# A change to a kernel

A Trainium2 kernel in raw Bass. Each change is traced through the code before it is run; then its result is given, and at the end why.

## The inputs

From the reference program:

~~~python
kernel_name = 'mk_perceiver_d1_seqx_r8_d2a0ea'
~~~

The reference program's inputs, by name, type and shape:

~~~text
x: float32 [128, 32, 128]
ctx_768: float32 [128, 257, 96]
L0_xattn_Wq: float32 [128, 1024]
L0_xattn_Wk: float32 [96, 1024]
L0_xattn_Wv: float32 [96, 1024]
L0_xattn_Wo: float32 [1024, 128]
L0_xattn_bo: float32 [128]
L0_attn_mix_k: float32 [1, 1, 128]
L0_attn_mix_v: float32 [1, 1, 128]
L0_attn_mix_r: float32 [1, 1, 128]
L0_attn_W_key: float32 [128, 128]
L0_attn_W_value: float32 [128, 128]
L0_attn_W_receptance: float32 [128, 128]
L0_attn_W_output: float32 [128, 128]
L0_attn_time_decay: float32 [16]
L0_attn_time_first: float32 [16]
L0_ffn_Wr: float32 [8, 128]
L0_ffn_br: float32 [8]
L0_ffn_W1: float32 [8, 512, 128]
L0_ffn_b1: float32 [8, 512]
L0_ffn_W2: float32 [8, 128, 512]
L0_ffn_b2: float32 [8, 128]
~~~

## The kernel

This version passes the check below. Parts that the changes do not touch are left out, as marked.

~~~python
from contextlib import ExitStack
import concourse.bass as bass
from concourse import mybir
ALU = mybir.AluOpType
ACT = mybir.ActivationFunctionType
AX = mybir.AxisListType
F32 = mybir.dt.float32
F16 = mybir.dt.float16
I32 = mybir.dt.int32
U32 = mybir.dt.uint32
P = 128
EPS = 1e-5
FMAX = 3.4028234663852886e38
def wait(eng, sem, value):
    if isinstance(value, int) and value <= 0:
        return
    eng.wait_ge(sem, value)
class Chain:
    def __init__(self, eng, sem):
        self.eng, self.sem, self.base, self.count = eng, sem, 0, 0
    def at(self, base):
        self.base, self.count = base, 0
    def link(self, ins):
        self.count += 1
        ins.then_inc(self.sem, 1)
        self.eng.wait_ge(self.sem, self.base + self.count)
    def mark(self, ins):
        self.count += 1
        ins.then_inc(self.sem, 1)
def perceiver_layer_kernel(nc, x, ctx, Wq, Wk, Wv, Wo, bo, mix_k, mix_v, mix_r, W_key, W_value,
                           W_rec, W_out, decay, first, Wr, br, W1, b1, W2, b2, out):
    B, N, C = x.shape
    _, M, CC = ctx.shape
    HD = Wq.shape[1]
    H = 16
    D = HD // H
    SCALE = float(D) ** -0.5
    TOK = B * N
    G = TOK // P
    GB = P // N
    QT = H * N // P
    Q = H * N
    MC = M // P
    LAST = M - 1
    assert M == MC * P + 1 and Q == 512
    NP2 = 2
    CH = 8
    CT = G // CH
    SEQ = CT * GB
    T = CT * P
    E = Wr.shape[0]
    FF = W1.shape[1]
    FC = FF // P
    HS = C // H
    R3 = 3
    MG = 2
    MS = MG * GB
    MT = MG * P
    MCH = G // MG
    LR = R3 * QT
    RW = C + 3
    NT = G + E
    UN = 4
    NV = UN + 3
    NK = NT // UN + 2
    FAR = 1 << 20
    top = ExitStack()
    def sb(name, shape, dt=F32):
        return top.enter_context(nc.sbuf_tensor(name, shape, dt))
    def sem(name):
        return top.enter_context(nc.semaphore(name))
    with top:
        bank = [top.enter_context(nc.psum_tensor(f"bank{i}", [P, 512], F32)) for i in range(8)]
        R = sb("R", [P, G, RW])
        X = R[:, :, 0:C]
# ... lines 76 to 96 left out
        xT33 = sb("xT33", [P, MS, N + 1])
        dx = sb("dx", [P, MT])
        mdx = sb("mdx", [P, 2, MT])
        xm = sb("xm", [P, 2, MT])
# ... lines 101 to 104 left out
        ekv = sb("ekv", [P, MT])
# ... lines 106 to 109 left out
        sst = sb("sst", [P, 2, MT])
        num = sb("num", [P, MT])
# ... lines 112 to 119 left out
        mix = sb("mix", [P, 3])
        omm = sb("omm", [P, 1])
        dcy = sb("dcy", [P, 2])
        nlw = sb("nlw", [P, 2])
# ... lines 124 to 158 left out
        s_cT = sem("s_cT")
        s_q = sem("s_q")
        s_qh = sem("s_qh")
        s_ql = sem("s_ql")
# ... lines 163 to 170 left out
        s_L12 = sem("s_L12")
# ... lines 172 to 176 left out
        s_Ol = sem("s_Ol")
# ... lines 178 to 185 left out
        s_m = {n: sem("m_" + n) for n in ("w", "zero", "stat", "mv", "rs", "rs2", "xd", "xn", "xT", "xc", "k", "v", "r", "ek", "er", "er1", "sum",
                                          "esum", "dx", "mdx", "xm", "ekv", "fab", "cs", "st", "scl", "sst", "dn", "num", "dm",
                                          "rec", "o", "y", "res", "stat3")}
# ... lines 189 to 210 left out
        def asb(name, shape, dt=F32):
            return arena.enter_context(nc.sbuf_tensor(name, shape, dt))
# ... lines 213 to 227 left out
        Z = asb("Z", [P, NP2, GB, QT, CC], F16)
        MP = M + 1
# ... lines 230 to 244 left out
        wq_r = warena.enter_context(nc.sbuf_tensor("wq_r", [P, HD], F32))
        wk_r = warena.enter_context(nc.sbuf_tensor("wk_r", [CC, HD], F32))
        wv_r = warena.enter_context(nc.sbuf_tensor("wv_r", [CC, HD], F32))
        wo_r = warena.enter_context(nc.sbuf_tensor("wo_r", [P, H // 2, C], F32))
        wqT = warena.enter_context(nc.sbuf_tensor("wqT", [P, H // 2, P], F32))
        wkT = warena.enter_context(nc.sbuf_tensor("wkT", [P, H // 2, CC], F32))
        wvT = warena.enter_context(nc.sbuf_tensor("wvT", [P, H // 2, CC], F32))
# ... lines 252 to 254 left out
        def lsb(name, shape, dt=F32):
            return late.enter_context(nc.sbuf_tensor(name, shape, dt))
# ... lines 257 to 283 left out
        before = lsb("before", [P, G, E])
# ... lines 285 to 308 left out
        zdram = nc.dram_tensor("last_rows", [R3, B, CC], F16, kind="Internal").ap()
        SB = (0, 1, 2, 0)
        xt_dram = x.rearrange("(g b) n c -> (b n) g c", b=GB)
        out_rows = out.rearrange("b n c -> (b n) c")
        sorted_rows = nc.dram_tensor("sorted_rows", [NT * P, RW], F32, kind="Internal").ap()
        ctx_main = ctx[:, 0:MC * P, :].rearrange("b (p s) c -> p b s c", s=MC)
        col = lambda a: a.rearrange("a b c -> c (a b)")
        def heads(buf, k):
            return buf[:, :, :].rearrange("p (q two) c -> p two q c", two=2)[:, k % 2, 4 * (k // 2):4 * (k // 2) + 4, :]
        def where(it, j):
            return 8 * it + j, 2 * it + j // GB, j % GB, (j // GB) % NP2
        def pe_ctxT(n, s8, s4):
            wait(nc.tensor, s_clo, n + 1)
            wait(nc.tensor, s_cT, n)
            wait(nc.tensor, s_L12, n - 2)
            for half, src in enumerate((chi, clo)):
                for c in range(MC):
                    last = nc.tensor.transpose(bankh[7][0:CC, (half * MC + c) * P:(half * MC + c + 1) * P],
                                               src[:, s8, c, :], ident[:, :])
            last.then_inc(s_ctxT, 1)
        def pe_scores(n, par, b, s4, tiles):
            wait(nc.tensor, s_cT, n + 1)
            wait(nc.tensor, s_lcol, n + 1)
            for t in tiles:
                wait(nc.tensor, s_exp, QT * n + 1 if t == 3 else QT * (n - 1) + (t or 3) + 1)
                for k, (w, c) in enumerate(((qh, 0), (qh, 1), (ql, 0))):
                    last = nc.tensor.matmul(bank[SB[t]][:, 0:M], w[:, par, b, t * P:(t + 1) * P],
                                            cT[:, s4, c, 0:M], start=(k == 0), stop=(k == 2))
                last.then_inc(s_S, 1)
        QB = (0, 1, 6, 0)
        def pe_q(k, c, tok, b=3, free=None):
            wait(nc.tensor, s_ql, k if free is None else free)
            for hh in range(QT):
                h = QT * c + hh
                for k, (w, a) in enumerate(((Ahi, x1h), (Ahi, x1l), (Alo, x1h))):
                    last = nc.tensor.matmul(bank[b][0:CC, hh * P:(hh + 1) * P], w[:, h, :], a[:, tok],
                                            start=(k == 0), stop=(k == 2))
            last.then_inc(s_q, 1)
        def pe_pv(n, par, s8, gp, b, pairs):
            wait(nc.tensor, s_Ol, n)
            k = 0
            for w, p, s in ((chi, Th, s_Th), (clo, Th, None), (chi, Tl, s_Tl)):
                for c in range(MC):
# ... lines 352 to 354 left out
                    k += 1
            wait(nc.tensor, s_L12, n + 1)
            if b == 0:
                wait(nc.tensor, s_z[gp], 16 * QT * pairs)
            for t in range(QT):
                last = nc.tensor.matmul(bank[6][0:CC, t * P:(t + 1) * P], Z[:, gp, b, t, :], L12[:, par, :],
                                        start=False, stop=(t == QT - 1))
            last.then_inc(s_PV, 1)
        def pe_y(n, part, par):
            wait(nc.tensor, s_res, n - 5)
            for h in range(part * QT, part * QT + QT):
                for k, (o, w) in enumerate(((Oh, Bhi), (Oh, Blo), (Ol, Bhi))):
                    last = nc.tensor.matmul(bank[7][:, 512 - C:512], o[:, par, h, :], w[:, h, :],
                                            start=(h == part * QT and k == 0), stop=(h == part * QT + QT - 1 and k == 2))
            last.then_inc(s_y, 1)
        def pe_probsT(n, par, c):
            wait(nc.tensor, s_Tl, MC * (n - 1) + c + 1)
            for t in range(QT):
                last = nc.tensor.transpose(bank[4 + c][:, t * P:(t + 1) * P], Pn[:, par, t, c * P:(c + 1) * P],
                                           identf[:, :])
            last.then_inc(s_T, 1)
        def exists(n, last=B):
            return not isinstance(n, int) or 0 <= n < last
        def pe_step(it, j):
            n, g, jj, gp = where(it, j)
            if exists(n + 2):
                if exists(n - 6):
                    wait(nc.tensor, s_res, n - 5)
                pe_ctxT(n + 2, (j + 2) % NC8, (j + 2) % 4)
            if exists(n + 1):
                if (j + 1) % GB == 0:
                    wait(nc.tensor, s_ql, n + 5)
                pe_scores(n + 1, ((j + 1) // GB) % NP2, (j + 1) % GB, (j + 1) % 4, (0, 1, 2))
            if exists(n + 5):
                pe_mix_free(it, j)
                pe_q(n + 5, (j + 1) % GB, bass.ds(P * (g + 1 + (jj + 1) // GB), P))
            if exists(n - 5):
                if exists(n + 2):
                    wait(nc.tensor, s_cT, n + 3)
                else:
                    wait(nc.tensor, s_L12, min(n, B))
                if jj == 1:
                    wait(nc.tensor, s_Ol, GB * g)
                pe_y(n, (jj + 3) % GB, gp if jj == 0 else 1 - gp)
            if exists(n + 1):
                pe_scores(n + 1, ((j + 1) // GB) % NP2, (j + 1) % GB, (j + 1) % 4, (3,))
            if exists(n - 1):
                pe_pv(n - 1, (j - 1) % NP2, (j - 1) % NC8, ((j - 1) // GB) % NP2, (j - 1) % GB,
                      it + 1 + (j - 1) // NC8)
            if exists(n + 2):
                wait(nc.tensor, s_cT, n + 3)
            else:
                wait(nc.tensor, s_L12, min(n, B))
            if exists(n):
                wait(nc.tensor, s_elo, n + 1)
                nc.tensor.transpose(bankh[7][:, 0:P], e12p[:, n_par(j), :], ident[:, :]).then_inc(s_left, 1)
                wait(nc.tensor, s_pn, n + 1)
                pe_probsT(n, n_par(j), 0)
            pe_mix(it, j, n)
            if exists(n):
                pe_probsT(n, n_par(j), 1)
        def chunk(it, back):
            c = it - back
            return c if exists(c, MCH) else None
        def pe_mix_free(it, j):
            if j == 0 and chunk(it, 2) is not None:
                wait(nc.tensor, s_m["xc"], it - 1)
            if j == 1 and chunk(it, 2) is not None:
                wait(nc.tensor, s_m["ek"], it - 1)
            if j == 5 and chunk(it, 3) is not None:
                wait(nc.tensor, s_m["res"], it - 2)
            if j == 2 and chunk(it, 2) is not None:
                wait(nc.tensor, s_m["esum"], it - 1)
            if j == 3 and chunk(it, 2) is not None:
                wait(nc.tensor, s_m["ekv"], it - 1)
            if j == 4 and chunk(it, 2) is not None:
                wait(nc.tensor, s_m["er"], it - 1)
        def pe_mix_bank(it, j, n):
            if exists(n + 5):
                wait(nc.tensor, s_ql, n + 6)
            else:
                wait(nc.tensor, s_ql, B)
                pe_mix_free(it, j)
        def pe_mix(it, j, n):
# ... lines 439 to 449 left out
                nc.tensor.matmul(bank[3][:, 0:MT], wka[:, :], xT33[:, :, 1:N + 1], start=True, stop=False)
                nc.tensor.matmul(bank[3][:, 0:MT], wkb[:, :], xT33[:, :, 0:N], start=False, stop=True)\
                    .then_inc(s_m["k"], 1)
            if j == 4 and chunk(it, 3) is not None:
                c = it - 3
                pe_mix_bank(it, j, n)
                wait(nc.tensor, s_m["o"], c + 1)
# ... lines 457 to 460 left out
            if j == 1 and chunk(it, 2) is not None:
                c = it - 2
                pe_mix_bank(it, j, n)
                wait(nc.tensor, s_m["ek"], c + 1)
                nc.tensor.matmul(bank[3][:, 0:MT], blk[:, :], ek[:, :], start=True, stop=True).then_inc(s_m["sum"], 1)
            if j == 2 and chunk(it, 2) is not None:
                c = it - 2
                pe_mix_bank(it, j, n)
                wait(nc.tensor, s_m["xm"], 2 * c + 1)
                nc.tensor.matmul(bank[3][:, 0:MT], w2T[:, 1, :], xm[:, 0, :], start=True, stop=True).then_inc(s_m["v"], 1)
            if j == 3 and chunk(it, 2) is not None:
                c = it - 2
                pe_mix_bank(it, j, n)
                wait(nc.tensor, s_m["xm"], 2 * c + 2)
                nc.tensor.matmul(bank[3][:, 0:MT], w2T[:, 2, :], xm[:, 1, :], start=True, stop=True).then_inc(s_m["r"], 1)
        def n_par(j):
            return j % NP2
        def act_step(it, j):
            n, g, jj, gp = where(it, j)
            if exists(n - 1):
                wait(nc.scalar, s_PV, n - 2)
                for c in range(MC):
                    wait(nc.scalar, s_T, MC * (n - 1) + c + 1)
                    nc.scalar.activation(Th[:, n_par(j - 1), c, :], bank[4 + c][:, :], ACT.Copy).then_inc(s_Th, 1)
            if exists(n + 2):
                act_cT(n + 2, (j + 2) % 4)
            for t in range(QT):
                if exists(n + 1):
                    if t == 0:
                        wait(nc.scalar, s_elo, n)
                    wait(nc.scalar, s_nmax, QT * (n + 1) + t + 1)
# ... lines 492 to 496 left out
            if exists(n - 1):
# ... lines 498 to 500 left out
                nc.scalar.activation(Oh[:, ((j - 1) // GB) % NP2, :, ((j - 1) % GB) * N:((j - 1) % GB + 1) * N],
                                     bank[6][0:CC, :].rearrange("p (h t) -> p h t", h=H), ACT.Copy).then_inc(s_Oh, 1)
            act_mix(it, j)
        def act_cT(n, s4):
            wait(nc.scalar, s_ctxT, n + 1)
            nc.scalar.activation(cT[:, s4, :, 0:MC * P], bankh[7][0:CC, 0:2 * MC * P].rearrange("p (s m) -> p s m", s=2),
                                 ACT.Copy).then_inc(s_cT, 1)
        def act_mix(it, j):
            if j == -1 and chunk(it, 2) is not None:
                c = it - 2
                wait(nc.scalar, s_m["k"], c)
                wait(nc.scalar, s_m["xm"], 2 * c)
                wait(nc.scalar, s_m["xT"], c + 1)
                nc.scalar.activation(xT33[:, :, 1:N + 1], time(bank[3][:, 0:MT]), ACT.Copy).then_inc(s_m["xc"], 1)
            if j == 0 and chunk(it, 2) is not None:
                c = it - 2
                wait(nc.scalar, s_m["ekv"], c)
                wait(nc.scalar, s_m["k"], c + 1)
                nc.scalar.activation(ek[:, :], bank[3][:, 0:MT], ACT.Exp).then_inc(s_m["ek"], 1)
                wait(nc.scalar, s_m["xm"], 2 * c)
                wait(nc.scalar, s_m["dx"], c + 1)
                for k in range(2):
                    last = nc.scalar.activation(mdx[:, k, :], dx[:, :], ACT.Copy, scale=mix[:, 1 + k:2 + k])
                last.then_inc(s_m["mdx"], 1)
            if j == 1 and chunk(it, 2) is not None:
                c = it - 2
                wait(nc.scalar, s_m["dn"], c)
                wait(nc.scalar, s_m["fab"], 2 * c)
                wait(nc.scalar, s_m["sum"], c + 1)
                nc.scalar.activation(esum[:, :], bank[3][:, 0:MT], ACT.Copy).then_inc(s_m["esum"], 1)
            if j == 3 and chunk(it, 2) is not None:
                c = it - 2
                wait(nc.scalar, s_m["er1"], c)
                wait(nc.scalar, s_m["r"], c + 1)
                nc.scalar.activation(er[:, :], bank[3][:, 0:MT], ACT.Exp, scale=-1.0).then_inc(s_m["er"], 1)
                wait(nc.scalar, s_m["dm"], c)
                wait(nc.scalar, s_m["er"], c + 1)
                nc.scalar.activation(er1[:, :], er[:, :], ACT.Copy, bias=1.0).then_inc(s_m["er1"], 1)
        def q_view(buf, par, c):
            return buf[:, par, :, c * P:(c + 1) * P].rearrange("p b (h t) -> p h b t", h=QT)
        def act_q(k, par, c, b=3):
            wait(nc.scalar, s_q, k + 1)
            wait(nc.scalar, s_S, QT * (k - c) - QT * GB)
            nc.scalar.activation(q_view(qh, par, c), bank[b][0:CC, :].rearrange("p (h b t) -> p h b t", h=QT, b=GB),
                                 ACT.Copy).then_inc(s_qh, 1)
        def dve_q(k, par, c, b=3):
            wait(nc.vector, s_qh, k + 1)
            nc.vector.tensor_tensor(q_view(ql, par, c), bank[b][0:CC, :].rearrange("p (h b t) -> p h b t", h=QT, b=GB),
                                    q_view(qh, par, c), ALU.subtract).then_inc(s_ql, 1)
        def dve_step(it, j):
            n, g, jj, gp = where(it, j)
            for kind, t in (("max", 0), ("max", 1), ("low", 0), ("max", 2), ("low", 1), ("max", 3)):
                if kind == "low" and exists(n - 1):
                    if t == 1:
                        dve_stat_waits(it, j, n, g, jj)
                    wait(nc.vector, s_Th, MC * (n - 1) + t + 1)
                    nc.vector.tensor_tensor(Tl[:, n_par(j - 1), t, :], bank[4 + t][:, :], Th[:, n_par(j - 1), t, :],
                                            ALU.subtract).then_inc(s_Tl, 1)
                if t == 3:
                    if not exists(n - 1):
                        dve_stat_waits(it, j, n, g, jj)
                    dve_stat(it, j, g, jj, gp)
                    dve_mix_a(it, j)
                if kind == "max" and exists(n + 1):
                    wait(nc.vector, s_S, QT * (n + 1) + t + 1)
                    nc.vector.tensor_reduce(nmax[:, n_par(j + 1), t:t + 1], bank[SB[t]][:, 0:M], AX.X, ALU.max,
                                            negate=True).then_inc(s_nmax, 1)
            if jj == 1 and exists(g - 2, G):
                wait(nc.vector, s_m["stat"], g - 1)
            if exists(n + 5):
                dve_q(n + 5, (gp + 1 + (jj + 1) // GB) % NP2, (j + 1) % GB)
            if jj == 1 and exists(g - 2, G):
                nc.vector.bn_aggr(mv[:, gp, :], stats2[:, gp, :]).then_inc(s_m["mv"], 1)
            dve_mix_b(it, j)
            if exists(n + 1):
                wait(nc.vector, s_exp, QT * (n + 2))
                wait(nc.vector, s_pn, n)
                nc.vector.reciprocal(rsum[:, n_par(j + 1), :], sums[:, n_par(j + 1), :]).then_inc(s_rs, 1)
            if exists(n):
                wait(nc.vector, s_left, n + 1)
                wait(nc.vector, s_PV, n - 1)
                nc.vector.tensor_copy(L12[:, n_par(j), :], bankh[7][:, 0:P]).then_inc(s_L12, 1)
            if exists(n - 5):
                wait(nc.vector, s_y, n - 4)
                tile = X[:, bass.ds(g - (2 if jj == 0 else 1), 1), :].rearrange("p o c -> p (o c)")
                nc.vector.tensor_tensor(tile, tile, bank[7][:, 512 - C:512], ALU.add).then_inc(s_res, 1)
            if exists(n - 1):
                wait(nc.vector, s_Oh, n)
                sl = (slice(None), ((j - 1) // GB) % NP2, slice(None), slice(((j - 1) % GB) * N, ((j - 1) % GB + 1) * N))
                nc.vector.tensor_tensor(Ol[sl], bank[6][0:CC, :].rearrange("p (h t) -> p h t", h=H), Oh[sl],
                                        ALU.subtract).then_inc(s_Ol, 1)
            dve_mix_end(it, j)
        def dve_stat_waits(it, j, n, g, jj):
            if jj == 1 and exists(g - 2, G):
                wait(nc.vector, s_res, GB * (g - 1))
                wait(nc.vector, s_m["mv"], g - 3)
                wait(nc.vector, s_m["xd"], it - 1)
            if j == 5 and chunk(it, 3) is not None:
                wait(nc.vector, s_m["res"], it - 2)
        def dve_stat(it, j, g, jj, gp):
            if jj == 1 and exists(g - 2, G):
                nc.vector.bn_stats(stats2[:, gp, :],
                                   X[:, bass.ds(g - 2, 1), :].rearrange("p o c -> p (o c)")).then_inc(s_m["stat"], 1)
            if j == 5 and chunk(it, 3) is not None:
                c = it - 3
                for t in range(MG):
                    nc.vector.bn_stats(stats[:, bass.ds(MG * c + t, 1), :].rearrange("p o s -> p (o s)"),
                                       X[:, bass.ds(MG * c + t, 1), :].rearrange("p o c -> p (o c)")).then_inc(s_m["stat3"], 1)
        def dve_scans(c, k, half):
            wait(nc.vector, s_m["st"], 2 * c - 1 + k)
            wait(nc.vector, s_m["fab"], 2 * c + 1 + k)
            for b in range(half * MS // 2, (half + 1) * MS // 2):
                last = nc.vector.tensor_tensor_scan(cs[:, 1 - k, b, 1:N + 1], onesn[:, :],
                                                    fab[:, 1 - k, b * N:(b + 1) * N], 0.0, ALU.mult, ALU.add)
            last.then_inc(s_m["cs"], 1)
        def dve_state(c, k):
            wait(nc.vector, s_m["sst"], 2 * c)
            wait(nc.vector, s_m["st"], 2 * c + 1 + k)
            nc.vector.tensor_scalar(scl[:, 1 - k, :], sraw[:, 1 - k, :], -FMAX, FMAX, ALU.max, ALU.min)\
                .then_inc(s_m["scl"], 1)
            wait(nc.vector, s_m["scl"], 2 * c + 1 + k)
            nc.vector.scalar_tensor_tensor(sst[:, 1 - k, :], sraw[:, 1 - k, :], FMAX, scl[:, 1 - k, :],
                                           ALU.is_le, ALU.mult).then_inc(s_m["sst"], 1)
        def dve_mix_a(it, j):
            if j in (3, 4) and chunk(it, 2) is not None:
                dve_scans(it - 2, j - 3, 0)
            if j in (5, 6) and chunk(it, 2) is not None:
                dve_state(it - 2, j - 5)
        def dve_mix_b(it, j):
            if j in (3, 4) and chunk(it, 2) is not None:
                dve_scans(it - 2, j - 3, 1)
            if j == 5 and chunk(it, 2) is not None:
                c = it - 2
                wait(nc.vector, s_m["dm"], c)
                wait(nc.vector, s_m["esum"], c + 1)
                wait(nc.vector, s_m["sst"], 2 * c + 1)
                nc.vector.scalar_tensor_tensor(den[:, :], esum[:, :], nlw[:, 1:2], sst[:, 1, :], ALU.mult, ALU.add)\
                    .then_inc(s_m["dn"], 1)
                wait(nc.vector, s_m["rec"], c)
                wait(nc.vector, s_m["er1"], c + 1)
                wait(nc.vector, s_m["dn"], c + 1)
                nc.vector.scalar_tensor_tensor(denm[:, :], den[:, :], 1e-6, er1[:, :], ALU.max, ALU.mult)\
                    .then_inc(s_m["dm"], 1)
            if j == 6 and chunk(it, 2) is not None:
                c = it - 2
                wait(nc.vector, s_m["o"], c)
                wait(nc.vector, s_m["sst"], 2 * c + 2)
                nc.vector.scalar_tensor_tensor(num[:, :], ekv[:, :], nlw[:, 1:2], sst[:, 0, :], ALU.mult, ALU.add)\
                    .then_inc(s_m["num"], 1)
            if j == -1 and chunk(it, 3) is not None:
                c = it - 3
                wait(nc.vector, s_m["o"], c)
                wait(nc.vector, s_m["dm"], c + 1)
                nc.vector.reciprocal(rec[:, :], denm[:, :]).then_inc(s_m["rec"], 1)
        def dve_mix_end(it, j):
            if j == 4 and chunk(it, 3) is not None:
                c = it - 3
                wait(nc.vector, s_m["y"], c + 1)
                xc = X[:, bass.ds(MG * c, MG), :]
                nc.vector.tensor_tensor(xc, xc, bank[3][:, 0:MT].rearrange("p (t c) -> p t c", t=MG), ALU.add)\
                    .then_inc(s_m["res"], 1)
            if j == 2 and chunk(it, 2) is not None:
                c = it - 2
                wait(nc.vector, s_m["fab"], 2 * c)
                wait(nc.vector, s_m["num"], c)
                wait(nc.vector, s_m["ek"], c + 1)
                wait(nc.vector, s_m["v"], c + 1)
                nc.vector.tensor_tensor(ekv[:, :], ek[:, :], bank[3][:, 0:MT], ALU.mult).then_inc(s_m["ekv"], 1)
        def dve_cT(n, s4):
            wait(nc.vector, s_ctxT, n + 1)
            nc.vector.tensor_copy(cT[:, s4, :, 0:MC * P], bankh[7][0:CC, 0:2 * MC * P].rearrange("p (s m) -> p s m", s=2))\
                .then_inc(s_cT, 1)
        def pool_prep(n, s8, par, b):
            wait(nc.gpsimd, s_PV, n - 7)
            nc.gpsimd.tensor_tensor(chi[:, s8, :, :], raw[:, par, b, :, :],
                                    one[:, 0:1].unsqueeze(2).broadcast_to([P, MC, CC]), ALU.mult)\
                .then_inc(s_chi, 1)
            wait(nc.gpsimd, s_chi, n + 1)
            nc.gpsimd.tensor_tensor(clo[:, s8, :, :], raw[:, par, b, :, :], chi[:, s8, :, :], ALU.subtract)\
                .then_inc(s_clo, 1)
        def pool_last(n, s4):
            wait(nc.gpsimd, s_S, QT * (n - 3))
            nc.gpsimd.tensor_copy(cT[:, s4, :, MC * P:M], c256T[:, :, bass.ds(n, 1)]).then_inc(s_lcol, 1)
        def pool_step(it, j):
            n, g, jj, gp = where(it, j)
            if exists(n + 1):
# ... lines 687 to 696 left out
                nc.gpsimd.tensor_tensor(e12[:, 0:R3:2, :], lastcol.unsqueeze(1).broadcast_to([P, 2, QT]),
                                        one[:, 0:1].unsqueeze(2).broadcast_to([P, 2, QT]), ALU.mult).then_inc(s_ehi, 1)
                wait(nc.gpsimd, s_ehi, n + 2)
                nc.gpsimd.tensor_tensor(e12[:, 1, :], lastcol, e12[:, 0, :], ALU.subtract).then_inc(s_elo, 1)
# ... lines 701 to 706 left out
        def pool_mix(it, j):
            if j == 5 and chunk(it, 1) is not None:
# ... lines 709 to 711 left out
                wait(nc.gpsimd, s_m["xn"], c)
                nc.gpsimd.tensor_tensor(vep[:, :], mv[:, :, 1], consts[:, 0, :], ALU.add).then_inc(s_m["rs"], 1)
                wait(nc.gpsimd, s_m["rs"], r + 1)
                nc.gpsimd.tensor_tensor(rs0[:, :], vep[:, :], consts[:, 1, :], ALU.pow).then_inc(s_m["rs"], 1)
# ... lines 716 to 720 left out
                wait(nc.gpsimd, s_m["rs"], r + 5)
                nc.gpsimd.tensor_tensor(rsc[:, :], rsv[:, :], consts[:, 2, :], ALU.add).then_inc(s_m["rs"], 1)
                wait(nc.gpsimd, s_m["rs"], r + 6)
                wait(nc.gpsimd, s_m["xT"], c)
                nc.gpsimd.tensor_tensor(rst2[:, :], rs0[:, :], rsc[:, :], ALU.mult).then_inc(s_m["rs2"], 1)
            if j == 6 and chunk(it, 1) is not None:
                c = it - 1
                nc.gpsimd.tensor_tensor(xd[:, :, :], X[:, bass.ds(MG * c, MG), :],
                                        mv[:, :, 0:1].broadcast_to([P, MG, C]), ALU.subtract).then_inc(s_m["xd"], 1)
                wait(nc.gpsimd, s_m["rs2"], c + 1)
                wait(nc.gpsimd, s_m["xd"], c + 1)
                nc.gpsimd.tensor_tensor(xn2[:, :, :], xd[:, :, :], rst2[:, :].unsqueeze(2).broadcast_to([P, MG, C]),
                                        ALU.mult).then_inc(s_m["xn"], 1)
            if j == -1 and chunk(it, 2) is not None:
                c = it - 2
                wait(nc.gpsimd, s_m["mdx"], c)
                wait(nc.gpsimd, s_m["xc"], c + 1)
                nc.gpsimd.tensor_tensor(time(dx[:, :]), xT33[:, :, 1:N + 1], xT33[:, :, 0:N], ALU.subtract)\
                    .then_inc(s_m["dx"], 1)
            if j == -1 and chunk(it, 3) is not None:
                c = it - 3
                wait(nc.gpsimd, s_m["y"], c)
                wait(nc.gpsimd, s_m["num"], c + 1)
                wait(nc.gpsimd, s_m["rec"], c + 1)
                nc.gpsimd.tensor_tensor(oT[:, :], num[:, :], rec[:, :], ALU.mult).then_inc(s_m["o"], 1)
            if j == 0 and chunk(it, 2) is not None:
                c = it - 2
                wait(nc.gpsimd, s_m["v"], c)
                wait(nc.gpsimd, s_m["r"], c)
                wait(nc.gpsimd, s_m["mdx"], c + 1)
                for k in range(2):
                    nc.gpsimd.tensor_tensor(time(xm[:, k, :]), time(mdx[:, k, :]), xT33[:, :, 0:N], ALU.add)\
                        .then_inc(s_m["xm"], 1)
            if j == 1 and chunk(it, 2) is not None:
                c = it - 2
                wait(nc.gpsimd, s_m["cs"], 4 * c)
# ... lines 757 to 759 left out
            if j == 2 and chunk(it, 2) is not None:
                c = it - 2
                wait(nc.gpsimd, s_m["ekv"], c + 1)
                nc.gpsimd.tensor_tensor(time(fab[:, 0, :]), time(ekv[:, :]), over_seqs(iap[:, 1:N + 1]), ALU.mult)\
                    .then_inc(s_m["fab"], 1)
            if j in (3, 4) and chunk(it, 2) is not None:
                c, k = it - 2, 4 - j
                wait(nc.gpsimd, s_m["sst"], 2 * c)
                wait(nc.gpsimd, s_m["cs"], 4 * c + 2 * (j - 2))
                nc.gpsimd.tensor_tensor(time(sraw[:, k, :]), cs[:, k, :, 0:N], over_seqs(apw[:, 0:N]), ALU.mult)\
                    .then_inc(s_m["st"], 1)
        LIT = B // 8
        def pipeline(eng, step):
            for i in range(4):
                for j in range(-1, 7):
                    step(i, j)
            with eng.Fori(4, LIT - 1) as it:
                for j in range(-1, 7):
                    step(it, j)
            for j in range(-1, 7):
                step(LIT - 1, j)
            for j in range(-1, 5):
                step(LIT, j)
        def drain_mix(step):
            for j in range(5, 7):
                step(LIT, j)
            for j in range(-1, 7):
                step(LIT + 1, j)
            for j in range(-1, 6):
                step(LIT + 2, j)
        def time(a):
            return a.rearrange("p (s n) -> p s n", n=N)
        def over_seqs(a):
            return a.unsqueeze(1).broadcast_to([P, MS, N])
        def over_tiles(eng, step, routed=True):
            def block(it):
                pack = eng.value_load(pk[0:1, bass.ds(it, 1)], min_val=0, max_val=E ** NV - 1) if routed else None
                for u in range(1 - UN, 1):
                    step(it, u, lambda v: (pack // E ** (v + 5)) % E)
            for it in range(3):
                block(it)
            with eng.Fori(3, NT // UN) as it:
                block(it)
            for it in range(NT // UN, NK):
                block(it)
        LS = G + 6 + 5
        def dve_stats(k):
            nc.vector.bn_stats(stats[:, bass.ds(k, 1), :].rearrange("p o s -> p (o s)"),
                               X[:, bass.ds(k, 1), :].rearrange("p o c -> p (o c)")).then_inc(s_ln, 1)
        def dve_var(chain, base):
            chain.at(base + G)
            nc.vector.wait_ge(chain.sem, base + G)
            chain.mark(nc.vector.tensor_tensor(tmpv[:, :], stats[:, :, 1], stats[:, :, 4], ALU.add))
            chain.mark(nc.vector.tensor_tensor(std[:, :], stats[:, :, 1], stats[:, :, 4], ALU.subtract))
            chain.link(nc.vector.tensor_tensor(rst[:, :], stats[:, :, 2], stats[:, :, 5], ALU.add))
            chain.mark(nc.vector.tensor_scalar(mean[:, :], tmpv[:, :], 0.5, None, ALU.mult))
            chain.link(nc.vector.scalar_tensor_tensor(varp[:, :], std[:, :], 0.25, std[:, :], ALU.mult, ALU.mult))
            chain.link(nc.vector.tensor_scalar(tmpv[:, :], rst[:, :], 1.0 / C, EPS, ALU.mult, ALU.add))
        def dve_rstd(chain, phase):
            nc.vector.tensor_tensor(varp[:, :], varp[:, :], tmpv[:, :], ALU.add).then_inc(s_var, 1)
            nc.vector.wait_ge(s_var, phase)
            nc.vector.wait_ge(s_std, phase)
            chain.link(nc.vector.reciprocal(rst[:, :], std[:, :]))
            chain.link(nc.vector.tensor_tensor(tmpv[:, :], rst[:, :], rst[:, :], ALU.mult))
            chain.link(nc.vector.tensor_tensor(tmpv[:, :], tmpv[:, :], varp[:, :], ALU.mult))
            chain.link(nc.vector.tensor_scalar(tmpv[:, :], tmpv[:, :], -0.5, 1.5, ALU.mult, ALU.add))
            chain.link(nc.vector.tensor_tensor(rst[:, :], rst[:, :], tmpv[:, :], ALU.mult))
        def act_std(phase):
            nc.scalar.wait_ge(s_var, phase)
            nc.scalar.activation(std[:, :], varp[:, :], ACT.Sqrt).then_inc(s_std, 1)
        def dve_norm(i, par, s):
            for t in range(CT):
                k = CT * i + t
                last = nc.vector.tensor_scalar(xn[:, par, t, :], X[:, bass.ds(k, 1), :].rearrange("p o c -> p (o c)"),
                                               mean[:, bass.ds(k, 1)],
                                               rst[:, bass.ds(k, 1)], ALU.subtract, ALU.mult)
            last.then_inc(s, 1)
        def pe_norm_T(par, b, s):
            for t in range(CT):
                last = nc.tensor.transpose(bank[b][:, t * P:(t + 1) * P], xn[:, par, t, :], identf[:, :])
            last.then_inc(s, 1)
        @block.sync
        def _(sp):
            GX = G // 4
# ... lines 844 to 851 left out
            def load_ctx(g, par):
                b0 = GB * g
                wait(sp, s_clo, GB * (g - 1))
                sp.dma_start(raw[:, par, :, 0:MC, :], ctx_main[:, bass.ds(b0, GB), :, :]).then_inc(s_ctx[par], 16)
            def load_z(g, par):
                wait(sp, s_PV, GB * (g - 1))
                for t in range(QT):
                    sp.dma_start(Z[t:LR:QT, par, :, t, :], zdram[:, bass.ds(GB * g, GB), :]).then_inc(s_z[par], 16)
# ... lines 860 to 891 left out
            def load_tile(s, u):
                wait(sp, s_t["xn"], s - UN + 1)
                wait(sp, s_t["yb"], s - UN + 1)
                sp.dma_start(xs[:, u, :], sorted_rows[bass.ds(P * s, P), :]).then_inc(s_xs[u], 16)
# ... lines 896 to 1176 left out
            def dve_tables():
                dve.wait_ge(s_w2, 16 * (7 + 2 * HS))
                nc.vector.tensor_scalar(omm[:, :], mix[:, 0:1], -1.0, 1.0, ALU.mult, ALU.add).then_inc(s_tdve, 1)
                dve.wait_ge(s_texp, 1)
                nc.vector.tensor_scalar(nlw2[:, :], nlw[:, :], -1.0, None, ALU.mult).then_inc(s_tdve, 1)
                dve.wait_ge(s_texp, 2)
                nc.vector.reciprocal(iap[:, :], apw[:, :]).then_inc(s_tdve, 1)
                dve.wait_ge(s_w2Tc, 1)
                dve.wait_ge(s_tdve, 3)
                nc.vector.tensor_scalar(wka[:, :], w2T[:, 0, :], mix[:, 0:1], None, ALU.mult).then_inc(s_m["w"], 1)
                nc.vector.tensor_scalar(wkb[:, :], w2T[:, 0, :], omm[:, :], None, ALU.mult).then_inc(s_m["w"], 1)
# ... lines 1188 to 1308 left out
_INS = ['x', 'ctx_768', 'L0_xattn_Wq', 'L0_xattn_Wk', 'L0_xattn_Wv', 'L0_xattn_Wo', 'L0_xattn_bo',
# ... lines 1310 to 1312 left out
_OUTS = [((128, 32, 128), 'float32')]
def kernel(**inputs):
# ... lines 1315 to 1320 left out
    for name in _INS:
        a = _np.ascontiguousarray(inputs[name])
        arrays[f"in_{name}_dram"] = a
        args.append(nc.dram_tensor(f"in_{name}_dram", a.shape, _mybir.dt.from_np(a.dtype), kind="ExternalInput").ap())
    for i, (shape, dtype) in enumerate(_OUTS):
        dt = _mybir.dt.from_np(_np.dtype(dtype))
        args.append(nc.dram_tensor(f"out_{i}_dram", shape, dt, kind="ExternalOutput").ap())
# ... lines 1328 to 1331 left out
~~~

## The check

Each version is built for the chip and then run in the instruction-level simulator with its race detector on. The run must end, and the outputs must be finite and agree with the reference within bounds. A version can fail by a data race, a semaphore race, a deadlock, NaN or inf, wrong values, a read of memory that it has not written, or a refusal by the build. The simulator fills memory that was never written with NaN and refuses most reads of bytes that still belong to an earlier tile. The race detector takes semaphore waits and drains, with what follows from them, as order. Queue order serves between TensorE's matmuls and transposes, except in the row-tile case below; on another engine it does not order a compute instruction's write after an earlier compute instruction's read, whatever the distance. It also counts as data races, when nothing orders them, two engines on one PSUM bank and 32-partition quadrant, reads included; two matmuls from different row tiles of one tiling mode into one bank and quadrant; and two Pool instructions in which different Q7 cores both read or both write the same 16 partitions, the cores being counted from each operand's start partition. A wait on an engine's compute instruction covers its earlier compute instructions. Most reads of SBUF or PSUM bytes last written under another tensor's name are refused, padding included.

## Change 1, to the kernel above

~~~diff
--- before.py
+++ after.py
@@ -377,25 +377,17 @@
             return not isinstance(n, int) or 0 <= n < last
         def pe_step(it, j):
             n, g, jj, gp = where(it, j)
+            if exists(n + 1):
+                if (j + 1) % GB == 0:
+                    wait(nc.tensor, s_ql, n + 5)
+                pe_scores(n + 1, ((j + 1) // GB) % NP2, (j + 1) % GB, (j + 1) % 4, (0, 1, 2))
             if exists(n + 2):
                 if exists(n - 6):
                     wait(nc.tensor, s_res, n - 5)
                 pe_ctxT(n + 2, (j + 2) % NC8, (j + 2) % 4)
-            if exists(n + 1):
-                if (j + 1) % GB == 0:
-                    wait(nc.tensor, s_ql, n + 5)
-                pe_scores(n + 1, ((j + 1) // GB) % NP2, (j + 1) % GB, (j + 1) % 4, (0, 1, 2))
             if exists(n + 5):
                 pe_mix_free(it, j)
                 pe_q(n + 5, (j + 1) % GB, bass.ds(P * (g + 1 + (jj + 1) // GB), P))
-            if exists(n - 5):
-                if exists(n + 2):
-                    wait(nc.tensor, s_cT, n + 3)
-                else:
-                    wait(nc.tensor, s_L12, min(n, B))
-                if jj == 1:
-                    wait(nc.tensor, s_Ol, GB * g)
-                pe_y(n, (jj + 3) % GB, gp if jj == 0 else 1 - gp)
             if exists(n + 1):
                 pe_scores(n + 1, ((j + 1) // GB) % NP2, (j + 1) % GB, (j + 1) % 4, (3,))
             if exists(n - 1):
@@ -405,6 +397,10 @@
                 wait(nc.tensor, s_cT, n + 3)
             else:
                 wait(nc.tensor, s_L12, min(n, B))
+            if exists(n - 5):
+                if jj == 1:
+                    wait(nc.tensor, s_Ol, GB * g)
+                pe_y(n, (jj + 3) % GB, gp if jj == 0 else 1 - gp)
             if exists(n):
                 wait(nc.tensor, s_elo, n + 1)
                 nc.tensor.transpose(bankh[7][:, 0:P], e12p[:, n_par(j), :], ident[:, :]).then_inc(s_left, 1)
@@ -421,13 +417,13 @@
                 wait(nc.tensor, s_m["xc"], it - 1)
             if j == 1 and chunk(it, 2) is not None:
                 wait(nc.tensor, s_m["ek"], it - 1)
-            if j == 5 and chunk(it, 3) is not None:
+            if j == 6 and chunk(it, 3) is not None:
                 wait(nc.tensor, s_m["res"], it - 2)
             if j == 2 and chunk(it, 2) is not None:
                 wait(nc.tensor, s_m["esum"], it - 1)
             if j == 3 and chunk(it, 2) is not None:
                 wait(nc.tensor, s_m["ekv"], it - 1)
-            if j == 4 and chunk(it, 2) is not None:
+            if j in (4, 5) and chunk(it, 2) is not None:
                 wait(nc.tensor, s_m["er"], it - 1)
         def pe_mix_bank(it, j, n):
             if exists(n + 5):
@@ -450,7 +446,7 @@
                 nc.tensor.matmul(bank[3][:, 0:MT], wka[:, :], xT33[:, :, 1:N + 1], start=True, stop=False)
                 nc.tensor.matmul(bank[3][:, 0:MT], wkb[:, :], xT33[:, :, 0:N], start=False, stop=True)\
                     .then_inc(s_m["k"], 1)
-            if j == 4 and chunk(it, 3) is not None:
+            if j == 5 and chunk(it, 3) is not None:
                 c = it - 3
                 pe_mix_bank(it, j, n)
                 wait(nc.tensor, s_m["o"], c + 1)
@@ -466,12 +462,12 @@
             if j == 2 and chunk(it, 2) is not None:
                 c = it - 2
                 pe_mix_bank(it, j, n)
-                wait(nc.tensor, s_m["xm"], 2 * c + 1)
+                wait(nc.tensor, s_m["xm"], c + 1)
                 nc.tensor.matmul(bank[3][:, 0:MT], w2T[:, 1, :], xm[:, 0, :], start=True, stop=True).then_inc(s_m["v"], 1)
             if j == 3 and chunk(it, 2) is not None:
                 c = it - 2
                 pe_mix_bank(it, j, n)
-                wait(nc.tensor, s_m["xm"], 2 * c + 2)
+                wait(nc.tensor, s_m["xm"], c + 1)
                 nc.tensor.matmul(bank[3][:, 0:MT], w2T[:, 2, :], xm[:, 1, :], start=True, stop=True).then_inc(s_m["r"], 1)
         def n_par(j):
             return j % NP2
@@ -482,9 +478,9 @@
                 for c in range(MC):
                     wait(nc.scalar, s_T, MC * (n - 1) + c + 1)
                     nc.scalar.activation(Th[:, n_par(j - 1), c, :], bank[4 + c][:, :], ACT.Copy).then_inc(s_Th, 1)
-            if exists(n + 2):
-                act_cT(n + 2, (j + 2) % 4)
             for t in range(QT):
+                if t == 2 and exists(n + 2):
+                    act_cT(n + 2, (j + 2) % 4)
                 if exists(n + 1):
                     if t == 0:
                         wait(nc.scalar, s_elo, n)
@@ -509,7 +505,7 @@
             if j == -1 and chunk(it, 2) is not None:
                 c = it - 2
                 wait(nc.scalar, s_m["k"], c)
-                wait(nc.scalar, s_m["xm"], 2 * c)
+                wait(nc.scalar, s_m["xm"], c)
                 wait(nc.scalar, s_m["xT"], c + 1)
                 nc.scalar.activation(xT33[:, :, 1:N + 1], time(bank[3][:, 0:MT]), ACT.Copy).then_inc(s_m["xc"], 1)
             if j == 0 and chunk(it, 2) is not None:
@@ -517,11 +513,6 @@
                 wait(nc.scalar, s_m["ekv"], c)
                 wait(nc.scalar, s_m["k"], c + 1)
                 nc.scalar.activation(ek[:, :], bank[3][:, 0:MT], ACT.Exp).then_inc(s_m["ek"], 1)
-                wait(nc.scalar, s_m["xm"], 2 * c)
-                wait(nc.scalar, s_m["dx"], c + 1)
-                for k in range(2):
-                    last = nc.scalar.activation(mdx[:, k, :], dx[:, :], ACT.Copy, scale=mix[:, 1 + k:2 + k])
-                last.then_inc(s_m["mdx"], 1)
             if j == 1 and chunk(it, 2) is not None:
                 c = it - 2
                 wait(nc.scalar, s_m["dn"], c)
@@ -551,31 +542,28 @@
             n, g, jj, gp = where(it, j)
             for kind, t in (("max", 0), ("max", 1), ("low", 0), ("max", 2), ("low", 1), ("max", 3)):
                 if kind == "low" and exists(n - 1):
-                    if t == 1:
-                        dve_stat_waits(it, j, n, g, jj)
                     wait(nc.vector, s_Th, MC * (n - 1) + t + 1)
                     nc.vector.tensor_tensor(Tl[:, n_par(j - 1), t, :], bank[4 + t][:, :], Th[:, n_par(j - 1), t, :],
                                             ALU.subtract).then_inc(s_Tl, 1)
                 if t == 3:
-                    if not exists(n - 1):
-                        dve_stat_waits(it, j, n, g, jj)
-                    dve_stat(it, j, g, jj, gp)
-                    dve_mix_a(it, j)
+                    dve_stat_waits(it, j, n, g, jj)
                 if kind == "max" and exists(n + 1):
                     wait(nc.vector, s_S, QT * (n + 1) + t + 1)
                     nc.vector.tensor_reduce(nmax[:, n_par(j + 1), t:t + 1], bank[SB[t]][:, 0:M], AX.X, ALU.max,
                                             negate=True).then_inc(s_nmax, 1)
+            dve_stat(it, j, g, jj, gp)
+            dve_mix_a(it, j)
             if jj == 1 and exists(g - 2, G):
                 wait(nc.vector, s_m["stat"], g - 1)
             if exists(n + 5):
                 dve_q(n + 5, (gp + 1 + (jj + 1) // GB) % NP2, (j + 1) % GB)
             if jj == 1 and exists(g - 2, G):
                 nc.vector.bn_aggr(mv[:, gp, :], stats2[:, gp, :]).then_inc(s_m["mv"], 1)
-            dve_mix_b(it, j)
             if exists(n + 1):
                 wait(nc.vector, s_exp, QT * (n + 2))
                 wait(nc.vector, s_pn, n)
                 nc.vector.reciprocal(rsum[:, n_par(j + 1), :], sums[:, n_par(j + 1), :]).then_inc(s_rs, 1)
+            dve_mix_b(it, j)
             if exists(n):
                 wait(nc.vector, s_left, n + 1)
                 wait(nc.vector, s_PV, n - 1)
@@ -595,13 +583,13 @@
                 wait(nc.vector, s_res, GB * (g - 1))
                 wait(nc.vector, s_m["mv"], g - 3)
                 wait(nc.vector, s_m["xd"], it - 1)
-            if j == 5 and chunk(it, 3) is not None:
+            if j == 6 and chunk(it, 3) is not None:
                 wait(nc.vector, s_m["res"], it - 2)
         def dve_stat(it, j, g, jj, gp):
             if jj == 1 and exists(g - 2, G):
                 nc.vector.bn_stats(stats2[:, gp, :],
                                    X[:, bass.ds(g - 2, 1), :].rearrange("p o c -> p (o c)")).then_inc(s_m["stat"], 1)
-            if j == 5 and chunk(it, 3) is not None:
+            if j == 6 and chunk(it, 3) is not None:
                 c = it - 3
                 for t in range(MG):
                     nc.vector.bn_stats(stats[:, bass.ds(MG * c + t, 1), :].rearrange("p o s -> p (o s)"),
@@ -626,34 +614,34 @@
                 dve_scans(it - 2, j - 3, 0)
             if j in (5, 6) and chunk(it, 2) is not None:
                 dve_state(it - 2, j - 5)
-        def dve_mix_b(it, j):
-            if j in (3, 4) and chunk(it, 2) is not None:
-                dve_scans(it - 2, j - 3, 1)
-            if j == 5 and chunk(it, 2) is not None:
-                c = it - 2
+            if j == -1 and chunk(it, 3) is not None:
+                c = it - 3
                 wait(nc.vector, s_m["dm"], c)
                 wait(nc.vector, s_m["esum"], c + 1)
                 wait(nc.vector, s_m["sst"], 2 * c + 1)
                 nc.vector.scalar_tensor_tensor(den[:, :], esum[:, :], nlw[:, 1:2], sst[:, 1, :], ALU.mult, ALU.add)\
                     .then_inc(s_m["dn"], 1)
+        def dve_mix_b(it, j):
+            if j in (3, 4) and chunk(it, 2) is not None:
+                dve_scans(it - 2, j - 3, 1)
+            if j == -1 and chunk(it, 3) is not None:
+                c = it - 3
+                wait(nc.vector, s_m["o"], c)
+                wait(nc.vector, s_m["sst"], 2 * c + 2)
+                nc.vector.scalar_tensor_tensor(num[:, :], ekv[:, :], nlw[:, 1:2], sst[:, 0, :], ALU.mult, ALU.add)\
+                    .then_inc(s_m["num"], 1)
                 wait(nc.vector, s_m["rec"], c)
                 wait(nc.vector, s_m["er1"], c + 1)
                 wait(nc.vector, s_m["dn"], c + 1)
                 nc.vector.scalar_tensor_tensor(denm[:, :], den[:, :], 1e-6, er1[:, :], ALU.max, ALU.mult)\
                     .then_inc(s_m["dm"], 1)
-            if j == 6 and chunk(it, 2) is not None:
-                c = it - 2
-                wait(nc.vector, s_m["o"], c)
-                wait(nc.vector, s_m["sst"], 2 * c + 2)
-                nc.vector.scalar_tensor_tensor(num[:, :], ekv[:, :], nlw[:, 1:2], sst[:, 0, :], ALU.mult, ALU.add)\
-                    .then_inc(s_m["num"], 1)
-            if j == -1 and chunk(it, 3) is not None:
+            if j == 0 and chunk(it, 3) is not None:
                 c = it - 3
                 wait(nc.vector, s_m["o"], c)
                 wait(nc.vector, s_m["dm"], c + 1)
                 nc.vector.reciprocal(rec[:, :], denm[:, :]).then_inc(s_m["rec"], 1)
         def dve_mix_end(it, j):
-            if j == 4 and chunk(it, 3) is not None:
+            if j == 5 and chunk(it, 3) is not None:
                 c = it - 3
                 wait(nc.vector, s_m["y"], c + 1)
                 xc = X[:, bass.ds(MG * c, MG), :]
@@ -733,11 +721,10 @@
                                         ALU.mult).then_inc(s_m["xn"], 1)
             if j == -1 and chunk(it, 2) is not None:
                 c = it - 2
-                wait(nc.gpsimd, s_m["mdx"], c)
                 wait(nc.gpsimd, s_m["xc"], c + 1)
                 nc.gpsimd.tensor_tensor(time(dx[:, :]), xT33[:, :, 1:N + 1], xT33[:, :, 0:N], ALU.subtract)\
                     .then_inc(s_m["dx"], 1)
-            if j == -1 and chunk(it, 3) is not None:
+            if j == 0 and chunk(it, 3) is not None:
                 c = it - 3
                 wait(nc.gpsimd, s_m["y"], c)
                 wait(nc.gpsimd, s_m["num"], c + 1)
@@ -747,10 +734,13 @@
                 c = it - 2
                 wait(nc.gpsimd, s_m["v"], c)
                 wait(nc.gpsimd, s_m["r"], c)
+                wait(nc.gpsimd, s_m["dx"], c + 1)
+                nc.gpsimd.tensor_tensor(mdx[:, :, :], dx[:, :].unsqueeze(1).broadcast_to([P, 2, MT]),
+                                        mix[:, 1:3].unsqueeze(2).broadcast_to([P, 2, MT]), ALU.mult).then_inc(s_m["mdx"], 1)
                 wait(nc.gpsimd, s_m["mdx"], c + 1)
                 for k in range(2):
-                    nc.gpsimd.tensor_tensor(time(xm[:, k, :]), time(mdx[:, k, :]), xT33[:, :, 0:N], ALU.add)\
-                        .then_inc(s_m["xm"], 1)
+                    last = nc.gpsimd.tensor_tensor(time(xm[:, k, :]), time(mdx[:, k, :]), xT33[:, :, 0:N], ALU.add)
+                last.then_inc(s_m["xm"], 1)
             if j == 1 and chunk(it, 2) is not None:
                 c = it - 2
                 wait(nc.gpsimd, s_m["cs"], 4 * c)
@@ -785,7 +775,7 @@
                 step(LIT, j)
             for j in range(-1, 7):
                 step(LIT + 1, j)
-            for j in range(-1, 6):
+            for j in range(-1, 7):
                 step(LIT + 2, j)
         def time(a):
             return a.rearrange("p (s n) -> p s n", n=N)
~~~

### Trace

1. Hunks in order.
- `pe_step`: scores t=0..2 (banks 0,1,2) go ahead of `pe_ctxT` (bank 7). `pe_y` (bank 7, columns 384..511) goes after `pe_pv`.
- `pe_mix_free`: the `res` wait goes from j=5 to j=6. The `er` wait now serves j=4 and j=5.
- `pe_mix`: the y product (bank 3) goes to j=5. The `xm` thresholds are halved.
- `act_step`: `act_cT` sits between exps 1 and 2.
- `act_mix`: the `xm` threshold changes and the mdx copies are removed.
- `dve_step`: stat, `dve_mix_a` and `dve_mix_b` move later.
- `dve_stat`: stat3 goes to j=6.
- DVE mix: den, num and denm go to j=-1 of the next `it`, rec to j=0, res to the end of j=5.
- Pool: the `mdx` wait on dx is removed, o goes to j=0, mdx is made on Pool, and xm increments once.
- `drain_mix` runs through (LIT+2, 6).
Sizes: B=128, N=32, C=128, G=32, GB=4, QT=4, MT=256, LIT=16, MCH=16.

2. Does the new PE/ACT order deadlock? At n=20, scores(21) wait for `s_cT` 22, from the previous ACT step. `pe_ctxT(22)` waits for `s_res` 15 and `s_L12` 20, both from DVE step 19. ACT exps 0 and 1 need only the first two scores, issued before ctxT. Score t=3 needs exp t=0. PE then waits for `s_cT` 23, which ACT gives after exp 1. No cycle appears in the printed lines. The inside of the exp loop is left out.

3. Is bank 7 still exclusive? ctxT(n+2) is read by ACT, and `wait(nc.tensor, s_cT, n + 3)` stands before `pe_y`. The e12p transpose follows on PE. DVE copies L12 after `s_left`, then reads y after `s_y` n-4. The next PE write waits for both `s_L12` n+1 and `s_res` n-4. In the tail (n=127), `s_L12` min(n,B) and the `s_res` wait inside `pe_y` do the same. Closed.

4. Is Oh overwritten under y? At n=4g, `pe_y` reads parity gp for part 3. ACT writes Oh parity gp at n=4g+1, after PV(4g), whose PE instruction follows that y. ACT's wait before Oh is in left-out lines. Ol waits for `s_Oh`, and `s_Ol` GB*g at jj=1 covers group g-1. Nothing printed is broken here.

5. xm counting: Pool now increments once per chunk, after both k. Chunk 0 gives 1, and PE waits for c+1=1 for v and for r. ACT's xc for chunk c waits for c. Consistent.

6. Pool mdx: is there a write after an unfinished read? mdx(c) waits for `v` c. PE v(c-1) waited for `xm` c, which covers the older mdx reads. dx(c) waits for `xc` c+1, and that xc waited for `xm` c, which follows Pool's read of dx. mdx is [P,2,MT] and both broadcasts match it, all in SBUF. mix arrives by a load; ACT formerly read it and Pool now does. Pool's start waits are left out, but its dx input comes through ACT's xc, after ACT's setup.

7. The delayed num/den chain: den(c) at (c+3,-1) reads esum(c), and ACT's next esum at (c+3,1) waits for `dn` c+1. er1 waits for `dm`. ekv(c+1) waits for `num` c+1. The next sst write waits for `st`, which depends on `cs` scans issued after den and num. rec at j=0 waits for `dm` c+1, Pool's o at j=0 waits for `rec` c+1, and y at j=5 waits for `o` c+1. Ordered.

8. stat3 at (18,6) reads X for chunk 15 after `res` 16, given by DVE at (18,5). The longer drain includes it. Closed.

9. Bank 3 in the steady loop. The y product is issued at the end of (it,5) and DVE reads it in `dve_mix_end` at j=5. At (it,6), `pe_mix_free` waits for `res` it-2 = c+1, before `pe_q` rewrites bank 3. At j=5, q and y come after `er`. Good for it=3..14.

10. The same bank where `exists(n + 5)` is false. From (15,3) on there is no `pe_q`, so `pe_mix_free` is called only through `pe_mix_bank`, and only at a j holding a mix product. No printed product stands at j=6. The xT product lies in left-out lines; ACT's reader of `bank[3]` at j=-1 waits for `xT` c+1, and `pe_mix_free` first waits for `xc` at j=0, which places xT at j=-1. For j=-1, `pe_mix_free` has no wait. So is the `res` wait lost in the tail?

11. it=15 to 16: res(12) ends DVE step (15,5). At (15,6), n=126, `pe_probsT` waits for `s_Tl` 251, from DVE step 126, which is later than res(12). xT(14) at (16,-1) is therefore ordered.

12. it=16 to 17: PE y(13) is at (16,5), n=133, and DVE reads bank 3 with it at the end of (16,5), as res(13), count 14. PE (16,6), n=134, has none of the attention parts: `exists(129)` is false. Only `s_L12` 128 is waited for. PE (17,-1), n=135, repeats that, and `pe_mix_bank` gives `s_ql` 128 and an empty `pe_mix_free`. Chunk(17,2)=15 then writes xT(15) to bank 3.

13. Can the input of xT(15) bring the order? It needs xn(15), made by Pool at (16,6). xn needs rs2 and xd, and through them mv for tiles 30 and 31. Tile 31 has g-2=31, g=33, jj=1: that is DVE step (16,5). There `bn_aggr(...).then_inc(s_m["mv"], 1)` stands before `dve_mix_end`. Waiting for that mv covers DVE only up to bn_aggr, not the later res(13). Before the change res(13) ended (16,4), ahead of this mv, and the chain mv, Pool, xn, PE covered it. The move to j=5 put it behind.

14. Other paths to PE: printed Pool work at (16,5) and (16,6) waits for `xn`, `rs`, `xT`, `rs2` and `xd`, none given after res(13). ACT work between has no later DVE wait passed to PE. `o` 14 is from (16,0). DVE's (16,6) stat3 waits for `res` 14, but nothing carries it to PE before xT(15). TensorE's write of bank 3 and VectorE's read of the same bank and quadrants are unordered. The Trainium skill's PSUM page says the hardware does not arbitrate such a pair and raises a collision, so semaphores must guard by bank. The xT issue lines are left out, so an explicit `res` wait there cannot be excluded; no printed line shows one.

15. Last y: y(15) at (18,5) follows `o` 16, which needs rec(15) from DVE (18,0), after res(14). y(14) waits for `er` 16. Both are closed; only xT(15) stays open.

16. Forecast: the PE and ACT reordering, the counts and the Pool mdx hold. The ranking finding is the drain: res(13), moved after the mv of the same step, is not ordered before xT(15) overwrites bank 3, because the new j=6 `res` wait is never executed there. That is a PSUM data race by order, even if Pool's long chain usually hides it in time. The remaining doubt is the left-out xT lines.

Verdict before the run: it fails with a data race (chance of passing: 23 in 100).

### Result

The version failed with a data race.

~~~text
PsumBankConflict: PSUM bank conflict (core 0): PE WRITE(bank3) and the earlier DVE READ(bank3) both use PSUM bank 3, partitions 0-31, and nothing orders them: the earlier instruction is DVE instruction #1980 and engine PE is only synchronized with DVE instructions through #1979.
Prior Instruction I-12137 : DVE TensorTensor wait:S[m_y]>=14 out=[dt.float32@R_set+3406:[[4192, 128], [131, 2], [1, 128]]] in=[dt.float32@R_set+3406:[[4192, 128], [131, 2], [1, 128]], dt.float32@bank3_set:[[512, 128], [1, 256]]] op=AluOpType.add  update:S[m_res]++1
Current Instruction I-8471 :  PE Matmult wait:S[m_xn]>=16 out=[dt.float32@bank3_set:[[512, 128], [1, 128]]] in=[dt.float32@identf_set:[[128, 128], [1, 128]], dt.float32@xn2_set:[[256, 128], [1, 128]]] start_tensor_calc=True stop_tensor_calc=True is_transpose=True tile_size=(128, 128) tile_position=(0, 0) 
~~~

## Trying a fix

Steps 12 to 14 found this: the PE write that waits for `m_xn` 16 is xT(15), and DVE #1980, waiting for `m_y` 14, is res(13). The repair must execute the j=6 `res` wait where `pe_q` is absent; `pe_step` covers every drain step.

~~~diff
--- before.py
+++ after.py
@@ -389,4 +389,6 @@
                 pe_mix_free(it, j)
                 pe_q(n + 5, (j + 1) % GB, bass.ds(P * (g + 1 + (jj + 1) // GB), P))
+            elif j == 6:
+                pe_mix_free(it, j)
             if exists(n + 1):
                 pe_scores(n + 1, ((j + 1) // GB) % NP2, (j + 1) % GB, (j + 1) % 4, (3,))
~~~

At (16,6) PE now waits for `res` 14, which DVE gives at (16,5), so xT(15) follows the bank 3 read. The added waits at (15,6), (17,6) and (18,6) ask for 13, 15 and 16, each given one step earlier from a y product already issued, so no cycle appears. A second fault in the left-out stages after the drain remains possible but seems less likely. Chance of passing: 88 in 100.

The patched version passed the check.

The run confirms that ordering `res` 14 before the (17,-1) write clears the check; nothing was run on a chip. The patch cures the fault and keeps the whole change. The wait at (16,6) decides. Those at (15,6), (17,6) and (18,6) close no race that the printed lines show. The one at (15,6) holds nothing back either: score t=3 already waits for exp 0 of n=127, whose `nmax` comes from DVE step 126, after `res` 13, and `pe_pv` follows that score in PE's queue. The repair need not be this one: any executed PE wait for `res` 14 between y(13) and xT(15) would give the same order. No run tested the hunks singly.

## Why change 1 failed

The message gives the rule: two engines on one PSUM bank and quadrant need an order, and the PSUM page agrees that hardware does not arbitrate. In the passing kernel no printed line executed a PE wait on `m_res` in the tail either; the add ended step (16,4), so the `mv` chain from (16,5) covered it. A chip would collide whenever the two overlap; how often is not run.

The trace in hindsight. The forecast was right. Steps 12 to 14 decided it, and they hold. Steps 10 and 14 rested on left-out xT lines, placing xT at j=-1 by inference; the failing run settles that no wait there ordered the add first. Step 13 also rested on Pool's wait for `mv`, which is left out; the message agrees with it, since PE is synchronized with DVE through #1979, the instruction just before the add. Step 2 (the exp loop) and steps 4 and 6 also leaned on left-out lines; the patched version's pass supports them for the simulator only.

To carry over. When a PSUM reader and its guard wait both move one step later in a software pipeline, check that in the drain either the guard is executed or another chain of waits gives the order. Check too that any wait chain which used to cover the reader does not now end at an earlier instruction of the same step.
